# A change to a kernel

A Trainium2 kernel in Tile. Each change is traced through the code before it is run; then its result is given, and at the end why.

## The reference

~~~python
import numpy as np
import jax
import jax.numpy as jnp
def _softmax(x, axis=-1):
    return jax.nn.softmax(x, axis=axis)
def _gelu(x):
    return jax.nn.gelu(x, approximate=True)
def _silu(x):
    return jax.nn.silu(x)
def _sigmoid(x):
    return jax.nn.sigmoid(x)
def _layernorm(x, axis=-1, eps=1e-5):
    m = jnp.mean(x, axis=axis, keepdims=True)
    v = jnp.var(x, axis=axis, keepdims=True)
    return (x - m) / jnp.sqrt(v + eps)
def _scatter_add(tgt, idx, src, axis=0):
    return tgt.at[idx].add(src)
def _segment_sum(src, seg, n):
    return jax.ops.segment_sum(src, seg, n)
kernel_name = 'mk_rec_standalone_d1_rec_9f20fc'
def setup_inputs(seed: int = 0):
    np.random.seed(seed)
    _w = jnp.asarray
    def _rec_inputs():
        import jax
        import jax.numpy as jnp
        _rk = jax.random.key(seed)
        r_sparse_embedding = -9.29491e-06 + 0.100016 * jax.random.normal(jax.random.fold_in(_rk, 1), (1024, 39, 64), jnp.float32)
        return r_sparse_embedding
    r_sparse_embedding = _rec_inputs()
    def _L0_rec_setup():
        import jax, jax.numpy as jnp
        import numpy as np
        B, F, E = (2048, 39, 64)
        HID = [64, 64, 64]
        def _cin_layer(Xk, X0, W, b):
            O = W.shape[0]
            Hk, Fdim = (Xk.shape[1], X0.shape[1])
            Wr = W.reshape(O, Hk, Fdim)
            return jnp.einsum('bhe,bfe,ohf->boe', Xk, X0, Wr) + b[None, :, None]
        key = jax.random.key(seed)
        ks = jax.random.split(key, 10)
        x = jax.random.normal(ks[0], (B, F, E), dtype=jnp.float32) * 0.1
        in0, in12 = (F * F, F * HID[0])
        W0 = jax.random.normal(ks[1], (HID[0], in0), dtype=jnp.float32) * 0.02
        b0 = jnp.zeros((HID[0],), dtype=jnp.float32)
        W1 = jax.random.normal(ks[2], (HID[1], in12), dtype=jnp.float32) * 0.02
        b1 = jnp.zeros((HID[1],), dtype=jnp.float32)
        W2 = jax.random.normal(ks[3], (HID[2], in12), dtype=jnp.float32) * 0.02
        b2 = jnp.zeros((HID[2],), dtype=jnp.float32)
        fc_w = jax.random.normal(ks[4], (1, sum(HID)), dtype=jnp.float32) * 0.05
        fc_b = jnp.zeros((1,), dtype=jnp.float32)
        return {'sparse_embedding': x, 'W0': W0, 'b0': b0, 'W1': W1, 'b1': b1, 'W2': W2, 'b2': b2, 'fc_w': fc_w, 'fc_b': fc_b}
    _L0_rec_all = _L0_rec_setup()
    _L0_rec_in = {k: v for k, v in _L0_rec_all.items() if k in ('W0', 'b0', 'W1', 'b1', 'W2', 'b2', 'fc_w', 'fc_b', )}
    del _L0_rec_all
    return {
        "r_sparse_embedding": r_sparse_embedding,
        "L0_rec_W0": _L0_rec_in["W0"],
        "L0_rec_b0": _L0_rec_in["b0"],
        "L0_rec_W1": _L0_rec_in["W1"],
        "L0_rec_b1": _L0_rec_in["b1"],
        "L0_rec_W2": _L0_rec_in["W2"],
        "L0_rec_b2": _L0_rec_in["b2"],
        "L0_rec_fc_w": _L0_rec_in["fc_w"],
        "L0_rec_fc_b": _L0_rec_in["fc_b"],
    }
def reference(r_sparse_embedding, L0_rec_W0, L0_rec_b0, L0_rec_W1, L0_rec_b1, L0_rec_W2, L0_rec_b2, L0_rec_fc_w, L0_rec_fc_b):
    import jax
    import jax.numpy as jnp
    def _L0_rec_ref(sparse_embedding, W0, b0, W1, b1, W2, b2, fc_w, fc_b):
        import jax, jax.numpy as jnp
        import numpy as np
        B, F, E = (2048, 39, 64)
        HID = [64, 64, 64]
        def _cin_layer(Xk, X0, W, b):
            O = W.shape[0]
            Hk, Fdim = (Xk.shape[1], X0.shape[1])
            Wr = W.reshape(O, Hk, Fdim)
            return jnp.einsum('bhe,bfe,ohf->boe', Xk, X0, Wr) + b[None, :, None]
        X0 = sparse_embedding
        Xk = X0
        outs = []
        for W, b in ((W0, b0), (W1, b1), (W2, b2)):
            Xk = _cin_layer(Xk, X0, W, b)
            outs.append(Xk.sum(axis=-1))
        cin_output = jnp.concatenate(outs, axis=-1)
        return cin_output @ fc_w.T + fc_b
    y = _L0_rec_ref(r_sparse_embedding, L0_rec_W0, L0_rec_b0, L0_rec_W1, L0_rec_b1, L0_rec_W2, L0_rec_b2, L0_rec_fc_w, L0_rec_fc_b)
    return y
~~~

## The kernel

This version passes the check below.

~~~python
from contextlib import ExitStack
import concourse.bass as bass
import concourse.tile as tile
from concourse import mybir
from concourse._compat import with_exitstack
F32 = mybir.dt.float32
I32 = mybir.dt.int32
AF = mybir.ActivationFunctionType
ALU = mybir.AluOpType
AX = mybir.AxisListType
B, F, E, H = 1024, 39, 64, 64
FH = F * H
FT = F + 1
NG = 3
K = NG * F
NX = 128 - K
NT = 5
STEP = (0, 2, 2, 3, 1)
BASE = (0, 35, 11, 1, 17)
OFFSET = (0, 1, 3, 2, -1)
ONLY = 9
PAIRS = ((0, 1), (0, 2), (3, 1), (3, 2), (0, 4), (3, 4))
NPAIR = len(PAIRS)
SQUARE = 32
NCHUNK = NPAIR + 2
MM = 512
SUB = 1024
BLK = 2048
NA = 10
NQ = NA // 2
NW = 3
NF = F // NW
BB = BLK // E
SB = SUB // E
NBLK = B // BB
NTAB = 3
NY = 3
YB = B // 4
U_STEPS = ((10, -29), (20, -8), (23, -2), (25, -36), (28, 32))
V_STEPS = ((0, -3), (20, 6), (25, 33), (28, -35), (31, -39))
def label(i, row):
    if row < K:
        return (row % F + BASE[i] + STEP[i] * (row // F)) % F
    e = row - K
    if i == NT - 1 and e < ONLY:
        return F
    return 3 * e + (e >= ONLY) + (e > ONLY) + OFFSET[i]
def small_labels(r):
    u = 4 + r + 2 * min(r, 23) + sum(by for at, by in U_STEPS if r >= at)
    return u, u + sum(by for at, by in V_STEPS if r >= at)
def split(labels, taken):
    rows = []
    for row, ab in enumerate(labels):
        key = tuple(sorted(ab))
        if key not in taken:
            taken.add(key)
            rows.append((row, *ab))
    runs = []
    while rows:
        n = 1
        if len(rows) > 1:
            by = [y - x for x, y in zip(rows[0], rows[1])]
            kind = (rows[0][1] == rows[0][2], rows[0][2] == F)
            while (
                n < len(rows)
                and by[0] == 1
                and by[1] > 0
                and by[2] == (0 if kind[1] else by[1])
                and [y - x for x, y in zip(rows[n - 1], rows[n])] == by
                and (rows[n][1] == rows[n][2], rows[n][2] == F) == kind
            ):
                n += 1
        row, p, q = rows[0]
        runs.append((row, n, p, q, by[1] if n > 1 else 1, by[2] if n > 1 else 1))
        rows = rows[n:]
    return runs
_taken = set()
RUNS = [
    split([(label(i, row), label(k, row)) for row in range(128)], _taken) for i, k in PAIRS
]
RUNS.append(split([small_labels(r) for r in range(SQUARE)], _taken))
RUNS.append(split([(small_labels(r)[0], F) for r in range(SQUARE)], _taken))
assert _taken == {(a, b) for a in range(F) for b in range(a, FT)}
assert max(2 * s + b for s, b in zip(STEP, BASE)) <= F
@with_exitstack
def cin_kernel(ctx: ExitStack, tc: tile.TileContext, x, w0t, b0, w1, b1, w2, b2, fc_w, fc_b, out):
    nc = tc.nc
    PSUM = bass.MemoryType.PSUM
    DRAM = bass.MemoryType.DRAM
    const = ctx.enter_context(tc.tile_pool(name="const", bufs=1))
    dram = ctx.enter_context(tc.tile_pool(name="dram", bufs=1, space=DRAM))
    prods = ctx.enter_context(tc.tile_pool(name="prods", bufs=4))
    psum = ctx.enter_context(tc.tile_pool(name="psum", bufs=8, space=PSUM))
    ctx.enter_context(tc.manual_schedule())
    xv = x.rearrange("b f e -> f b e")
    xd = [dram.tile([2 * FT, BLK], F32, name=f"xd{k}") for k in range(NTAB)]
    xh = [dram.tile([F, SUB], F32, name=f"xh{k}") for k in range(2)]
    def bank(name):
        return psum.tile([128, MM], F32, name=name, tag="po")
    def load(n, engine=nc.sync):
        first = n % 2 * FT
        engine.dma_start(
            xd[n // 2 % NTAB][first : first + F].rearrange("f (b e) -> f b e", e=E),
            xv[:, n * BB : (n + 1) * BB, :],
        )
    def gather_rows(dst, table, k):
        nc.gpsimd.indirect_dma_start(
            dst, None, table, bass.IndirectOffsetOnAxis(ap=lists[:, k : k + 1], axis=0)
        )
    def roll(n, tiles=range(NT)):
        for i in tiles:
            k = n % 2 * NT + i
            gather_rows(rt[n % 2][:, i], xd[n // 2 % NTAB][: FT if k < NT else 2 * FT], k)
    def roll_small(n):
        table = xd[n // 2 % NTAB].rearrange("f (t c) -> (f t) c", c=SUB)
        for k, dst in enumerate((ut, vt)):
            gather_rows(dst[n // 2 % 2], table, 2 * NT + k)
    wa = const.tile([128, NCHUNK, 3 * H], F32, name="wa")
    columns = const.tile([128, 3], F32, name="columns")
    v2 = const.tile([128, 128], F32, name="v2")
    v2v = v2.rearrange("p (low s b) -> p low s b", s=2, b=32)
    twice = const.tile([128, H, 2], F32, name="twice")
    b2s = const.tile([H, 1], F32, name="b2s")
    b1s = const.tile([128, 1], F32, name="b1s")
    b0s = const.tile([128, 1], F32, name="b0s")
    fc0s = columns[:, 1:2]
    fcb = const.tile([NY * 32, 1], F32, name="fcb")
    wfin = const.tile([H + F, 1], F32, name="wfin")
    kfin = const.tile([NY * 32, 1], F32, name="kfin")
    lists = const.tile([128, 2 * NT + 2], I32, name="lists")
    rt = [const.tile([128, NT, BLK], F32, name=f"r{k}") for k in range(2)]
    ut = [const.tile([128, SUB], F32, name=f"u{k}") for k in range(2)]
    vt = [const.tile([128, SUB], F32, name=f"v{k}") for k in range(2)]
    ones = const.tile([16, 2, 128], F32, name="ones")
    ones1 = const.tile([16, 2, 128], F32, name="ones1")
    ones0 = const.tile([16, 2, 128], F32, name="ones0")
    both = const.tile([128, F * FT], F32, name="both")
    pairs = const.tile([128, NCHUNK, 128], F32, name="pairs")
    unit = const.tile([128, 128], F32, name="unit")
    def product(n, c, cols=slice(0, BLK), p=None):
        if p is None:
            p = prods.tile([128, BLK], F32, name="p", tag="p")
        if c < NPAIR:
            i, k = PAIRS[c]
            r = rt[n % 2]
            nc.vector.tensor_tensor(p[:, cols], r[:, i, cols], r[:, k, cols], ALU.mult)
        else:
            nc.vector.tensor_tensor(p[:, 0:SUB], ut[n // 2 % 2], vt[n // 2 % 2], ALU.mult)
        return p
    prep = tc.tile_pool(name="prep", bufs=1)
    with prep as prep:
        w2s = prep.tile([128, FH // 2], F32, name="w2s")
        w1s = prep.tile([128, FH // 2], F32, name="w1s")
        w0s = prep.tile([NW * F, NF * H], F32, name="w0s")
        flat = prep.tile([128, 4, NA, 32], F32, name="flat")
        fcrow = prep.tile([1, 3 * H], F32, name="fcrow")
        fcrow2 = prep.tile([1, 2, H, 2], F32, name="fcrow2")
        fc2 = prep.tile([128, H], F32, name="fc2")
        warm = prep.tile([1, 1], F32, name="warm")
        place = prep.tile([128, 1], I32, name="place")
        apart = prep.tile([128, 128], I32, name="apart")
        shifts = prep.tile([128, 3, NT], F32, name="shifts")
        steps_at = prep.tile([128, 2, 5], F32, name="steps_at")
        steps_by = prep.tile([128, 2, 5], F32, name="steps_by")
        lane = prep.tile([128, 1], I32, name="lane")
        parity = prep.tile([128, 2], I32, name="parity")
        mask = prep.tile([128, 2], F32, name="mask")
        nc.vector.memset(ones, 1.0)
        nc.vector.memset(fc2, 0.0)
        nc.vector.memset(v2, 0.0)
        nc.vector.memset(warm, 0.0)
        nc.vector.memset(wfin[0:H], 1.0)
        nc.sync.dma_start(fcrow, fc_w)
        def load_half(k):
            nc.scalar.dma_start(
                xh[k].rearrange("f (b e) -> b f e", e=E), x[k * SB : (k + 1) * SB]
            )
        nc.scalar.dma_start(w2s, w2.rearrange("o (s n) -> (o s) n", s=2))
        load_half(0)
        nc.scalar.dma_start(w0s, w0t.rearrange("b (s a) h -> (b s) (a h)", s=NW))
        nc.scalar.dma_start(w1s, w1.rearrange("o (s n) -> (o s) n", s=2))
        load_half(1)
        nc.gpsimd.iota(place, pattern=[[0, 1]], base=0, channel_multiplier=1)
        nc.gpsimd.iota(apart, pattern=[[1, 128]], base=0, channel_multiplier=-1)
        nc.scalar.copy(warm, warm)
        nc.scalar.copy(
            pairs.rearrange("p c n -> p (c n)"),
            nc.const_aps.tensor(0.0, (128, NCHUNK * 128), F32),
        )
        pv = [bank("pv") for _ in range(2)]
        pt = [bank("pt") for _ in range(2)] + pv
        idle = bank("idle")
        pw = [bank("pw") for _ in range(2)]
        small = bank("small")
        def spin(n=1, cols=MM // 2):
            for _ in range(n):
                nc.tensor.matmul(
                    idle[:, 0:cols],
                    nc.const_aps.tensor(1.0, (128, 128), F32),
                    nc.const_aps.tensor(1.0, (128, cols), F32),
                    start=True,
                    stop=True,
                )
        spin()
        tmp = prep.tile([128, 16], F32, name="tmp")
        wide = prep.tile([128, 5, NT], F32, name="wide")
        fields_of = prep.tile([128, NT], F32, name="fields_of")
        used = [0]
        def new():
            used[0] += 1
            return tmp[:, used[0] - 1 : used[0]]
        def step(x, at, by, out=None):
            out = new() if out is None else out
            nc.vector.tensor_scalar(out, x, at, by, ALU.is_ge, ALU.mult)
            return out
        def fused(out, x, scalar, y, op0, op1):
            nc.vector.scalar_tensor_tensor(out, x, scalar, y, op0, op1)
        row, j, f0, late, v, extra = (new() for _ in range(6))
        nc.vector.tensor_scalar(parity[:, 1:2], place, 1, None, ALU.bitwise_and)
        nc.gpsimd.tensor_copy(mask[:, 1:2], parity[:, 1:2])
        nc.gpsimd.tensor_scalar(mask[:, 0:1], mask[:, 1:2], -1.0, 1.0, ALU.mult, ALU.add)
        for i in range(NT):
            at = OFFSET[i] - 3 * K + (0 if i < NT - 1 else -F)
            for k, by in enumerate((STEP[i], BASE[i], at)):
                nc.gpsimd.memset(shifts[:, k, i : i + 1], float(by))
        one = ones[0:1, 0, 0:1]
        def double(dst, src):
            for s in range(2):
                nc.gpsimd.tensor_copy(dst[:, :, s], src)
        def turn(dst, row):
            nc.tensor.matmul(dst, row, one, start=True, stop=True)
        def turn_row(h, at, row, k):
            turn(small[h : h + H, at : at + 1], row[:, k * H : k * H + H])
        def turn_twice(at, row, k):
            turn(small[:, at : at + 1], row[:, k].rearrange("p h s -> p (h s)"))
        double(fcrow2[:, 1], fcrow[:, 2 * H : 3 * H])
        double(fcrow2[:, 0], fcrow[:, H : 2 * H])
        for k, series in enumerate((U_STEPS, V_STEPS)):
            for i, (at, by) in enumerate(series):
                nc.gpsimd.memset(steps_at[:, k, i : i + 1], float(at))
                nc.gpsimd.memset(steps_by[:, k, i : i + 1], float(by))
        bothv = both.rearrange("p (a b) -> p a b", b=FT)
        nc.gpsimd.memset(bothv[0:H, :, F], 0.0)
        for h in (0, H):
            turn_row(h, 1, fcrow, 0)
        for at, k in ((0, 1), (6, 0)):
            turn_twice(at, fcrow2, k)
        turn_row(0, 2, fcrow, 2)
        spin(1, MM // 4)
        nc.vector.tensor_copy(row, place)
        step(row, F, 1.0, j)
        step(row, K + ONLY, 1.0, late)
        fused(j, row, 2.0 * F, j, ALU.is_ge, ALU.add)
        fused(v, row, float(K + ONLY + 1), late, ALU.is_ge, ALU.add)
        step(row, K, 1.0, extra)
        fused(f0, j, -float(F), row, ALU.mult, ALU.add)
        fused(v, row, 3.0, v, ALU.mult, ALU.add)
        nc.vector.tensor_scalar(wide[:, 0], shifts[:, 1], f0, None, ALU.add)
        nc.vector.tensor_scalar(wide[:, 3], shifts[:, 2], v, None, ALU.add)
        fused(wide[:, 1], shifts[:, 0], j, wide[:, 0], ALU.mult, ALU.add)
        nc.vector.tensor_scalar(
            wide[:, 3, NT - 1 : NT], wide[:, 3, NT - 1 : NT], late, float(F), ALU.mult, ALU.add
        )
        nc.vector.tensor_scalar(fc2[:, 0::32], mask, small[:, 0:1], None, ALU.mult)
        step(wide[:, 1], F, -float(F), wide[:, 2])
        nc.vector.tensor_tensor(wide[:, 1], wide[:, 1], wide[:, 2], ALU.add)
        nc.vector.tensor_tensor(wide[:, 4], wide[:, 3], wide[:, 1], ALU.subtract)
        fused(fields_of, wide[:, 4], extra, wide[:, 1], ALU.mult, ALU.add)
        nc.vector.tensor_copy(lists[:, 0:NT], fields_of)
        nc.vector.tensor_scalar(lists[:, NT : 2 * NT], fields_of, float(FT), None, ALU.add)
        def fill_ones(k, engine, src):
            engine.dma_start(xd[k][F::FT].rearrange("r (p c) -> p r c", c=128), src)
        nc.vector.tensor_scalar(unit, apart, 0, None, ALU.is_equal)
        for h in (0, H):
            rows = slice(h, h + H)
            nc.vector.tensor_copy(
                twice[rows], unit[rows, rows].unsqueeze(2).to_broadcast([H, H, 2])
            )
        r, most, seat, far = (new() for _ in range(4))
        both_of = prep.tile([128, 2], F32, name="both_of")
        jumps = prep.tile([128, 2], F32, name="jumps")
        nc.vector.tensor_scalar(lane, place, SQUARE - 1, None, ALU.bitwise_and)
        nc.vector.tensor_copy(r, lane)
        step(row, 32.0, 1.0, seat)
        nc.vector.tensor_scalar(steps_at, steps_at, r, None, ALU.is_le)
        nc.vector.tensor_scalar(most, r, 23.0, 2.0, ALU.min, ALU.mult)
        halves = [slice(0, SUB), slice(SUB, BLK)]
        for k, cols in enumerate(halves):
            for i in range(4):
                gather_rows(rt[0][:, i, cols], xh[k], i)
        load(1, nc.gpsimd)
        blocks = prep.tile([128, 2, 320], F32, name="blocks")
        w2v = w2s.rearrange("p (h f) -> p h f", f=F)
        for k in range(2):
            for u in range(2):
                f0 = u * 19 + k * 10
                nc.tensor.matmul(
                    pv[k][H * u : H * u + H, 0:320],
                    fc2,
                    w2v[:, :, f0 : f0 + 10],
                    start=True,
                    stop=True,
                )
        spin()
        def turn_w0(k):
            n = min(128, NF * H - k * 128)
            nc.tensor.transpose(
                pw[k // 4][0:n, k % 4 * NW * F : (k % 4 + 1) * NW * F],
                w0s[:, k * 128 : k * 128 + n],
                unit[0 : NW * F, 0 : NW * F],
            )
        for k in range(2):
            nc.vector.transpose(
                blocks[:, k].rearrange("p (f h) -> p f h", h=32),
                pv[k][:, 0:320].rearrange("p (h f) -> p f h", f=10),
            )
        nc.vector.tensor_tensor(steps_at, steps_at, steps_by, ALU.mult)
        fused(seat, row, 96.0, seat, ALU.is_ge, ALU.add)
        step(row, 64.0, 2.0 * FT - 1.0, far)
        nc.vector.tensor_reduce(jumps, steps_at, AX.X, ALU.add)
        fused(most, r, 4.0, most, ALU.add, ALU.add)
        column = blocks.rearrange("h k (f j) -> h (k f) j", j=32)[:, :, 0]
        def spread_v2(u, lo, n):
            rows = slice(H * u, H * u + H)
            nc.tensor.matmul(
                pv[u][:, 0:n],
                twice[rows].rearrange("p h s -> p (h s)"),
                column[rows, lo : lo + n],
                start=True,
                stop=True,
            )
        spread_v2(0, 0, 20)
        spread_v2(1, 1, 19)
        for k in range(7):
            turn_w0(k)
        for u, at, low, lo, n in ((0, 0, 1, 0, 20), (1, 0, 1, 20, 12), (1, 12, 0, 0, 7)):
            nc.vector.tensor_tensor(
                v2v[:, low, :, lo : lo + n],
                pv[u][:, at : at + n].unsqueeze(1).to_broadcast([128, 2, n]),
                mask.unsqueeze(2).to_broadcast([128, 2, n]),
                ALU.mult,
            )
        nc.vector.tensor_scalar(v2v[:, 0, :, F - 32], mask, small[:, 6:7], None, ALU.mult)
        both3 = both.rearrange("p (s a b) -> p s a b", s=NW, b=FT)
        for k, n in enumerate((8, 5)):
            for t in range(2):
                m = (n + 1 - t) // 2
                nc.scalar.copy(
                    both3[0:H, :, 8 * k + t : 8 * k + t + 2 * m - 1 : 2, 0:F],
                    pw[k][H * t : H * t + H, 0 : m * NW * F].rearrange(
                        "h (a b s) -> h s a b", b=F, s=NW
                    ),
                )
        nc.vector.tensor_tensor(seat, seat, far, ALU.add)
        nc.vector.tensor_tensor(both_of[:, 0:1], most, jumps[:, 0:1], ALU.add)
        nc.vector.tensor_tensor(both_of[:, 1:2], both_of[:, 0:1], jumps[:, 1:2], ALU.add)
        nc.vector.tensor_scalar(lists[:, 2 * NT :], both_of, 2.0, seat, ALU.mult, ALU.add)
        w1v = w1s.rearrange("o (h f) -> o h f", f=F)
        groups = [(k, min(NA * k, F - NA)) for k in range(4)]
        for k, a in groups:
            nc.tensor.matmul(
                pt[k][:, 0 : 32 * NA],
                v2,
                w1v[:, :, a : a + NA],
                start=True,
                stop=True,
            )
        for k, a in groups:
            nc.vector.transpose(
                flat[:, k], pt[k][:, 0 : 32 * NA].rearrange("p (h f) -> p f h", f=NA)
            )
        for k, a in groups:
            new = NA * k - a
            rows = slice(NA * k, a + NA)
            copy = nc.scalar.copy if k < 3 else nc.vector.tensor_copy
            copy(bothv[H:128, rows, 0:32], flat[H:128, k, new:])
            if k > 1:
                first = slice(0, 3) if k == 2 else slice(k, k + 1)
                nc.scalar.copy(
                    bothv[H:128, NA * first.start : rows.stop, 32:FT].rearrange(
                        "h (k a) b -> h k a b", k=first.stop - first.start
                    ),
                    flat[0:H, first, new:, 0 : FT - 32],
                )
        first = [prods.tile([128, BLK], F32, name="p", tag="p") for _ in range(3)]
    def weight_rows(c):
        for at, n, a, b, sa, sb in RUNS[c]:
            out = pairs[:, c, at : at + n]
            def diagonal(p, q, sp, sq):
                at, by = p * FT + q, sp * FT + sq
                return both[:, at : at + by * (n - 1) + 1 : by]
            if b == F or a == b:
                nc.scalar.copy(out, diagonal(a, b, sa, sb))
            else:
                nc.vector.tensor_tensor(
                    out, diagonal(a, b, sa, sb), diagonal(b, a, sb, sa), ALU.add
                )
    def spread(c):
        for n in (SQUARE, 2 * SQUARE):
            nc.scalar.copy(pairs[:, c, n : 2 * n], pairs[:, c, 0:n])
    turned = []
    def weight_turn(c):
        place = len(turned) % 4 * 128
        if not place:
            tr = bank("tr")
        else:
            tr = turned[-1]
        turned.append(tr)
        nc.tensor.transpose(tr[:, place : place + 128], pairs[:, c], unit)
        nc.scalar.copy(wa[:, c, 0 : 2 * H], tr[:, place : place + 2 * H])
        nc.scalar.copy(wa[:, c, 2 * H :], tr[:, place : place + H])
    work = ctx.enter_context(tc.tile_pool(name="work", bufs=2))
    sums = const.tile([H + F, B], F32, name="sums")
    po, g = {}, {}
    def open_block(n):
        if n not in po:
            po[n] = [bank("po") for _ in range(BLK // MM)]
    def multiply(n, c, p, quarters=range(BLK // MM)):
        open_block(n)
        for m in quarters:
            side = m % 2 * H
            nc.tensor.matmul(
                po[n][m],
                wa[:, c, side : side + 2 * H],
                p[:, bass.ts(m, MM)],
                start=n % 2 == 0 and c == 0,
                stop=n % 2 == 1 and c == NPAIR - 1,
            )
    def join(n, p):
        open_block(n + 1)
        def tiles(t, side):
            rows = slice(SQUARE * t, SQUARE * t + SQUARE)
            return rows, po[n + t // 2][2 * t % 4 + side]
        for side in range(2):
            for t in range(4):
                for half in range(2):
                    rows, dst = tiles(t, side)
                    at = (side + half) * H
                    nc.tensor.matmul(
                        dst[half * H : half * H + H],
                        wa[rows, NPAIR, at : at + H],
                        p[rows, bass.ts(side, MM)],
                        start=t >= 2,
                        stop=t < 2 and half == side,
                    )
        for t in range(4):
            for side in range(2):
                rows, dst = tiles(t, side)
                half = (1 - side) * H
                nc.tensor.matmul(
                    dst[half : half + H],
                    wa[rows, NPAIR + 1, H : 2 * H],
                    ut[n // 2 % 2][rows, bass.ts(side, MM)],
                    start=False,
                    stop=t < 2,
                )
    def fields(n):
        g[n] = []
        for m in range(BLK // SUB):
            gt = work.tile([H + F, SUB], F32, name="g", tag="g")
            nc.scalar.copy(gt[H : H + F], rt[n % 2][0:F, 0, bass.ts(m, SUB)])
            g[n].append(gt)
    def finish_bank(n, m, z):
        one, other = slice(m % 2 * H, m % 2 * H + H), slice((m + 1) % 2 * H, (m + 1) % 2 * H + H)
        nc.scalar.activation(z[one], po[n][m][other], AF.Identity, bias=fc0s[other])
        at = bass.ts(m % 2, MM)
        return lambda: nc.vector.scalar_tensor_tensor(
            g[n][m // 2][0:H, at], po[n][m][one], b0s[one], z[one], ALU.add, ALU.mult
        )
    def finish(n):
        z = [work.tile([128, MM], F32, name="z", tag="z") for _ in range(BLK // SUB)]
        then = [finish_bank(n, m, z[m // 2]) for m in range(BLK // MM)]
        for m in range(BLK // MM):
            then[m]()
            if m % 2:
                b_at = n * BB + m // 2 * SB
                nc.vector.tensor_reduce(
                    sums[:, b_at : b_at + SB],
                    g[n][m // 2].rearrange("p (b e) -> p b e", e=E),
                    AX.X,
                    ALU.add,
                )
    def finish_quarter(n, m):
        z = work.tile([128, MM], F32, name="z", tag="z")
        finish_bank(n, m, z)()
        b_at = n * BB + m * MM // E
        nc.vector.tensor_reduce(
            sums[:, b_at : b_at + MM // E],
            g[n][m // 2][:, bass.ts(m % 2, MM)].rearrange("p (b e) -> p b e", e=E),
            AX.X,
            ALU.add,
        )
    def last_weights(pk):
        for low, at, n in ((1, 0, 32), (0, 32, F - 32)):
            nc.tensor.matmul(
                pk[at : at + n, 0:1], v2v[:, low, 0, 0:n], b1s, start=True, stop=True
            )
        fc1 = v2v[:, 0, 0, F - 32 : FT - 32]
        total = pk[0 : NY * 32, 1:2]
        nc.tensor.matmul(total, b1s.to_broadcast([128, NY * 32]), fc1, start=True, stop=False)
        nc.tensor.matmul(
            total, b2s.to_broadcast([H, NY * 32]), columns[0:H, 2:3], start=False, stop=True
        )
        nc.scalar.copy(wfin[H : H + F], pk[0:F, 0:1])
        nc.scalar.activation(kfin, total, AF.Identity, bias=fcb, scale=float(E))
    AHEAD = 4
    TAIL = 2
    steps = []
    for n in range(0, NBLK, 2):
        steps += [(n, c) for c in range(NPAIR + 1)] + [(n + 1, c) for c in range(NPAIR)]
    over = {at: n for at, (n, c) in enumerate(steps) if c == NPAIR - n % 2}
    p = {}
    for k, (n, c) in enumerate(steps[:3]):
        p[n, c] = first[k]
        if k != 1:
            weight_rows(c)
        if not k:
            weight_turn(c)
            spin()
        if k < 2:
            for m in range(2):
                product(n, c, slice(m * MM, (m + 1) * MM), p[n, c])
                if not k and not m:
                    weight_rows(steps[1][1])
        else:
            product(n, c, halves[0], p[n, c])
    nc.scalar.copy(columns[0:H, 1:3], small[0:H, 1:3])
    nc.scalar.copy(fc0s[H:128], small[H:128, 1:2])
    for n, c in steps[:3]:
        product(n, c, halves[1], p[n, c])
    n, c = steps[3]
    weight_rows(c)
    p[n, c] = product(n, c, halves[0])
    product(n, c, halves[1], p[n, c])
    def fill_table():
        nc.scalar.copy(ones0, ones)
        fill_ones(0, nc.sync, ones0)
        for k in (1, 0):
            nc.sync.dma_start(xd[0][0:F, halves[k]], xh[k])
        roll(0, (4,))
        roll_small(0)
        roll(1)
        for h in (0, H):
            nc.gpsimd.dma_start(b0s[h : h + H], b0.rearrange("(h o) -> h o", o=1))
        nc.gpsimd.dma_start(b1s, b1.rearrange("(h o) -> h o", o=1).to_broadcast([H, 2]))
        nc.gpsimd.dma_start(b2s, b2.rearrange("(h o) -> h o", o=1))
        nc.gpsimd.dma_start(
            fcb, fc_b.rearrange("(p o) -> p o", o=1).to_broadcast([NY * 32, 1])
        )
        fill_ones(2, nc.gpsimd, ones)
    for k, (n, c) in enumerate(steps[:3]):
        multiply(n, c, p[n, c], (0,))
        if k < 2:
            weight_turn(steps[k + 1][1])
        if k == 0:
            fill_table()
        multiply(n, c, p[n, c], (1,))
    for at, (n, c) in enumerate(steps[:-TAIL]):
        if c == 0 and 2 <= n and n + 4 < NBLK:
            load(n + 4)
        quarters = range(BLK // MM)
        if at < 3:
            quarters = quarters[2:]
        if at < NPAIR and at > 1:
            multiply(n, c, p[n, c], quarters[:1])
            weight_turn(steps[at + 1][1])
            quarters = quarters[1:]
            if at == NPAIR - 1:
                multiply(n, c, p[n, c], quarters[:2])
                weight_turn(NPAIR + 1)
                quarters = quarters[2:]
        if c == NPAIR:
            join(n, p.pop((n, c)))
        else:
            multiply(n, c, p.pop((n, c)), quarters)
        if not at:
            fields(0)
            nc.scalar.copy(ones1, ones)
            fill_ones(1, nc.sync, ones1)
            for k in (2, 3):
                load(k)
        if at == NPAIR - 2:
            weight_rows(NPAIR + 1)
            for k in (NPAIR, NPAIR + 1):
                spread(k)
        if at - 1 in over:
            finish(over[at - 1])
            fields(over[at - 1] + 1)
        if at + AHEAD < len(steps):
            n, c = steps[at + AHEAD]
            if at + AHEAD <= NPAIR:
                weight_rows(c)
            p[n, c] = product(n, c)
            if c == NPAIR - 1 and n + 2 < NBLK:
                roll(n + 2)
                if n % 2 == 0:
                    roll_small(n + 2)
                if n < 2:
                    load(n + 4, nc.gpsimd)
    for m in range(BLK // MM):
        for n, c in steps[-TAIL:]:
            multiply(n, c, p[n, c], (m,))
        finish_quarter(NBLK - 1, m)
    last_weights(bank("pk"))
    y = const.tile([NY * 32, YB], F32, name="y")
    yl = const.tile([1, YB], F32, name="yl")
    outv = out.rearrange("(t b) o -> t (b o)", b=YB)
    done = YB - MM // E
    py = bank("py")
    for t in range(NY):
        nc.tensor.matmul(
            py[32 * t : 32 * t + 32, 0:YB],
            wfin.to_broadcast([H + F, 32]),
            sums[:, t * YB : t * YB + YB],
            start=True,
            stop=True,
        )
    nc.scalar.activation(y, py[0 : NY * 32, 0:YB], AF.Identity, bias=kfin)
    nc.sync.dma_start(outv[0:NY], y[0 : NY * 32 : 32])
    for lo, hi in ((0, done), (done, YB)):
        py = bank("py")[0:1, 0 : hi - lo]
        nc.tensor.matmul(
            py, wfin, sums[:, NY * YB + lo : NY * YB + hi], start=True, stop=True
        )
        if hi < YB:
            nc.scalar.activation(yl[:, lo:hi], py, AF.Identity, bias=kfin[0:1])
        else:
            nc.vector.tensor_scalar(yl[:, lo:hi], py, kfin[0:1], None, ALU.add)
    nc.scalar.dma_start(outv[NY : NY + 1], yl)
def kernel(
    r_sparse_embedding,
    L0_rec_W0,
    L0_rec_b0,
    L0_rec_W1,
    L0_rec_b1,
    L0_rec_W2,
    L0_rec_b2,
    L0_rec_fc_w,
    L0_rec_fc_b,
):
    import numpy as np
    import concourse.bacc as bacc
    from concourse.bass_utils import run_bass_kernel_spmd
    ins = {
        "x": r_sparse_embedding,
        "w0t": np.asarray(L0_rec_W0).reshape(H, F, F).transpose(2, 1, 0),
        "b0": L0_rec_b0,
        "w1": L0_rec_W1,
        "b1": L0_rec_b1,
        "w2": L0_rec_W2,
        "b2": L0_rec_b2,
        "fc_w": L0_rec_fc_w,
        "fc_b": L0_rec_fc_b,
    }
    nc = bacc.Bacc("TRN2", target_bir_lowering=False, num_devices=1)
    arrays, args = {}, []
    for name, a in ins.items():
        a = np.ascontiguousarray(a)
        arrays[f"in_{name}"] = a
        args.append(
            nc.dram_tensor(f"in_{name}", a.shape, mybir.dt.from_np(a.dtype), kind="ExternalInput").ap()
        )
    args.append(nc.dram_tensor("out_y", (B, 1), F32, kind="ExternalOutput").ap())
    with tile.TileContext(nc) as tc:
        cin_kernel(tc, *args)
    r = run_bass_kernel_spmd(nc, [arrays], core_ids=[0])
    return r.results[0]["out_y"]
~~~

## The check

Each version is built for the chip and then run in the instruction-level simulator with its race detector on. The run must end, and the outputs must be finite and agree with the reference within bounds. A version can fail by a data race, a semaphore race, a deadlock, NaN or inf, wrong values, a read of memory that it has not written, or a refusal by the build. The simulator fills memory that was never written with NaN and refuses most reads of bytes that still belong to an earlier tile. Tile gives a tile its slot at its first write; tiles of one tag take their slots in the order in which the code first writes them, while other ready work may be reordered; a deadlock over slots is found when the kernel is built.

## Change 1, to the kernel above

~~~diff
--- before.py
+++ after.py
@@ -94,7 +94,7 @@
     ctx.enter_context(tc.manual_schedule())
     xv = x.rearrange("b f e -> f b e")
     xd = [dram.tile([2 * FT, BLK], F32, name=f"xd{k}") for k in range(NTAB)]
-    xh = [dram.tile([F, SUB], F32, name=f"xh{k}") for k in range(2)]
+    xh = [dram.tile([FT, SUB], F32, name=f"xh{k}") for k in range(2)]
     def bank(name):
         return psum.tile([128, MM], F32, name=name, tag="po")
     def load(n, engine=nc.sync):
@@ -173,7 +173,7 @@
         nc.sync.dma_start(fcrow, fc_w)
         def load_half(k):
             nc.scalar.dma_start(
-                xh[k].rearrange("f (b e) -> b f e", e=E), x[k * SB : (k + 1) * SB]
+                xh[k][0:F].rearrange("f (b e) -> b f e", e=E), x[k * SB : (k + 1) * SB]
             )
         nc.scalar.dma_start(w2s, w2.rearrange("o (s n) -> (o s) n", s=2))
         load_half(0)
@@ -270,6 +270,10 @@
         nc.vector.tensor_scalar(lists[:, NT : 2 * NT], fields_of, float(FT), None, ALU.add)
         def fill_ones(k, engine, src):
             engine.dma_start(xd[k][F::FT].rearrange("r (p c) -> p r c", c=128), src)
+        for k in range(2):
+            nc.gpsimd.dma_start(
+                xh[k][F:FT].rearrange("r (p c) -> p r c", c=128), ones[0:8, 0:1]
+            )
         nc.vector.tensor_scalar(unit, apart, 0, None, ALU.is_equal)
         for h in (0, H):
             rows = slice(h, h + H)
@@ -287,8 +291,10 @@
         halves = [slice(0, SUB), slice(SUB, BLK)]
         for k, cols in enumerate(halves):
             for i in range(4):
-                gather_rows(rt[0][:, i, cols], xh[k], i)
+                gather_rows(rt[0][:, i, cols], xh[k][0:F], i)
         load(1, nc.gpsimd)
+        for k, cols in enumerate(halves):
+            gather_rows(rt[0][:, NT - 1, cols], xh[k], NT - 1)
         blocks = prep.tile([128, 2, 320], F32, name="blocks")
         w2v = w2s.rearrange("p (h f) -> p h f", f=F)
         for k in range(2):
@@ -536,8 +542,7 @@
         nc.scalar.copy(ones0, ones)
         fill_ones(0, nc.sync, ones0)
         for k in (1, 0):
-            nc.sync.dma_start(xd[0][0:F, halves[k]], xh[k])
-        roll(0, (4,))
+            nc.sync.dma_start(xd[0][0:F, halves[k]], xh[k][0:F])
         roll_small(0)
         roll(1)
         for h in (0, H):
@@ -575,6 +580,7 @@
             multiply(n, c, p.pop((n, c)), quarters)
         if not at:
             fields(0)
+        if at == 1:
             nc.scalar.copy(ones1, ones)
             fill_ones(1, nc.sync, ones1)
             for k in (2, 3):
~~~

### Trace

1. The diff, hunk by hunk.
 - `xh[k]` grows from [39, 1024] to [40, 1024] in DRAM.
 - `load_half` writes `xh[k][0:F]`.
 - Two new gpsimd DMAs write `xh[k][F:FT]` from `ones[0:8, 0:1]`.
 - The four early gathers per half read `xh[k][0:F]`. After `load(1, nc.gpsimd)`, two new gathers fill `rt[0][:, NT - 1, cols]` from all of `xh[k]` with list column 4.
 - In `fill_table` the copies to `xd[0]` read `xh[k][0:F]`, and `roll(0, (4,))` is gone.
 - The `ones1` copy, `fill_ones(1, ...)` and `load(2)`, `load(3)` move from trip `at == 0` to `at == 1`.
 - No PSUM bank or pool tag is touched.

2. Shapes of the load and copy. `xh[k][0:F]` is [39, 1024]; `"f (b e) -> b f e"` with e=64 gives [16, 39, 64]. The source `x[k * SB : (k + 1) * SB]` has SB = 1024/64 = 16, so [16, 39, 64]. The copy to `xd[0][0:F, halves[k]]` is [39, 1024] on both sides. These match.

3. The ones row. `xh[k][F:FT]` is [1, 1024]; `"r (p c) -> p r c"` with c=128 gives [8, 1, 128]. `ones` is [16, 2, 128], so `ones[0:8, 0:1]` is [8, 1, 128]. Total 1024 elements, the whole row 39. Both sides are F32, so there is no cast, and the DMA touches only SBUF and DRAM. The source is written by `nc.vector.memset(ones, 1.0)` near the start of prep, the sole writer of `ones`; later uses (`one`, `ones0`, `ones1`, `fill_ones(2, ...)`) only read it. No write-after-read hazard can form on it.

4. Does the new tile-4 gather index outside its table? Column 4 holds `fields_of[:, 4]`. For row < 117 the label is a field 0..38. For e = row - 117 in 0..8 it is F = 39. For e = 9 it is 27 + 1 + 0 - 1 = 27, and for e = 10 it is 30 + 1 + 1 - 1 = 31. The highest is 39, and the table now has 40 rows. Columns 0 to 3 must stay below 39 for the `[0:F]` table: column 2 has offset 3, e = 10 giving 30 + 2 + 3 = 35; column 3 gives 34; the others are lower, and main rows are reduced below 39 by the `step(wide[:, 1], F, ...)` lines. In bounds.

5. Who writes the bytes before the new gathers read? Rows 0..38 of `xh[k]` come from `load_half(k)` on the scalar queue, row 39 from the new gpsimd DMA. Both precede the gather in the code, on a tile whose accesses Tile tracks, so the gather takes waits on both. The same queue would not suffice: the Trainium skill's DMA page says that a DMA reading what an earlier DMA wrote needs the completion semaphore. That wait is generated, since the row-39 write and the full-table read overlap in one DRAM tile. The list is ready too: `nc.vector.tensor_copy(lists[:, 0:NT], fields_of)` is issued above.

6. Is the data the same as the removed gather's? `roll(0, (4,))` gathered `rt[0][:, 4]` in 2048-column rows from `xd[0][:FT]`. Its rows 0..38 were the two `xh` halves side by side, row 39 ones. The new pair writes columns 0..1023 from `xh[0]` and 1024..2047 from `xh[1]` with the same list column. The union covers all of `rt[0][:, 4]` with equal values. First readers are products c=4 and c=5, pairs (0,4) and (3,4), traced in the loop at `at` = 0 and 1, well after the gathers.

7. Does removing the roll lose an ordering that others need? `roll_small(0)` and `roll(1)` still read `xd[0]` whole. Its writers remain in front: `fill_ones(0, nc.sync, ones0)` for rows 39 and 79, the two copies for rows 0..38, and `load(1, nc.gpsimd)` for rows 40..78. Each takes its own dependency; none passed through the removed gather.

8. Can the gpsimd queue lock up? The new ones DMAs wait only for the vector memset. The new gathers wait for `lists`, `xh[0]` and `xh[1]`, exactly what the eight earlier gathers already need, plus the ones row issued earlier on the same queue. `load_half(1)` sits early on the scalar queue, and needs nothing from gpsimd. Vector work on the lists needs gpsimd's `shifts`, `mask` and the doubled rows, all issued before the ones DMAs. No cycle.

9. The moved block. `NBLK` = 32; `steps[5]` is (0, 5). At `at` = 1, `at + AHEAD` = 5 has c = 5 = NPAIR - 1, so `roll(2)` and `roll_small(2)` are issued in that trip and read `xd[1]`. Does the fill now come after them? Trip 1 in order: multiply, `if not at` (false), `if at == 1` doing `ones1`, `fill_ones(1)`, `load(2)`, `load(3)`, and only then the `at + AHEAD` block. `load(2)` writes rows 0..38 of `xd[1]`, `load(3)` rows 40..78, the fill rows 39 and 79. So every byte has its writer in front of `roll(2)`, if only just.

10. Names in that block: `k` is a fresh loop variable, and `n`, `c` are reassigned only afterwards. Trip 0 reaches `steps[4]`, c = 4, with no roll. `load(4, nc.gpsimd)` at trip 1 goes to `xd[2]`, whose ones come from `fill_ones(2, nc.gpsimd, ones)`. A later reuse, `load(6)` to `xd[0]` at n = 2, c = 0, is ordered behind the readers of `xd[0]`, as tracked accesses. `ones1` itself is written once, then read.

11. Reuse of `rt[0][:, 4]`: `roll(2)` overwrites it in trip 1, after product (0, 5) has just been traced. The vector readers come first in the code and give the gather its write-after-read wait; those readers themselves waited on the new gathers. Middle trips, e.g. n = 16, and the last block n = 31 are untouched.

12. Weighing. No fault stands. The riskiest new access is the full-table gather of `xh[k]` including row 39, closed by the 8 × 128 DMA into `xh[k][F:FT]` issued before it; next is the late `fill_ones(1)`, closed by its place ahead of `roll(2)` in trip 1. Forecast: the version runs to the end with correct values. The remaining doubt is how the extra DMAs on the gpsimd queue share completion semaphores, which the printed lines leave to Tile.

Verdict before the run: it passes the check (chance of passing: 90 in 100).

### Result

The version passed the check. It also gave the right result on a Trainium2 chip.

## Why change 1 passed

A near version produced NaN or inf:

~~~text
NonfiniteError: xd1_69 has 262144 nan elements, 100% of the runs that the gather moves
~~~

From that version to this one:

~~~diff
--- before.py
+++ after.py
@@ -581,5 +581,5 @@
         if not at:
             fields(0)
-        if at == 2:
+        if at == 1:
             nc.scalar.copy(ones1, ones)
             fill_ones(1, nc.sync, ones1)
~~~

The fragile place is the moved block in the main loop. `xd[1]` is first read by `roll(2)` and `roll_small(2)`. They are issued when `steps[at + AHEAD]` is (0, 5). `AHEAD` is 4 and (0, 5) is `steps[5]`, so that happens in trip 1, at the end of its body.

With `if at == 1:` the block runs earlier in that same trip. `load(2)` writes rows 0 to 38 of `xd[1]`, `load(3)` rows 40 to 78, and `fill_ones(1, nc.sync, ones1)` rows 39 and 79. Every row has a writer in front of its first reader, so Tile can make each gather wait for it.

The near version wrote `if at == 2:`. There the gathers came one trip before any write to `xd[1]`, so no earlier write existed to wait for. Its message names `xd1_69` with 262144 NaN elements. That is 128 rows of 2048, the size of one `roll` gather; a `roll_small` gather moves 131072.

The deciding rule is from Tile and the check: a dependency runs from a write to a read that the code places later, and unwritten memory is NaN. The early tile-4 gathers hold as well: row 39 of each `xh[k]` is written by the gpsimd DMA issued before them. The near version was not run on a chip.

The trace in hindsight. Step 9 decided it: it put `roll(2)` in trip 1 and the fill earlier in the same trip, with the margin rightly given as "if only just". Step 11 speaks of `rt[0][:, 4]`, whose only readers are the vector products; the scalar read in `fields(0)` concerns tile 0 and comes in trip 0, also ahead of `roll(2)`. Step 12 ranks the row-39 gather first, though the near run shows that the moved block fails if it comes one trip later. Its remaining doubt, how DMAs share completion semaphores, was a guess about unprinted behaviour; the pass and the correct chip run settle it for this version.

To carry over. When table writes move to a later trip of a loop that issues gathers `AHEAD` steps early, compute the trip in which the first gather is issued and check that every row's write precedes it in the code, in that trip or earlier.
